# A change to a kernel

A Trainium2 kernel in Tile for eight cores. Each change is traced through the code before it is run; then its result is given, and at the end why.

## The inputs

From the reference program:

~~~python
kernel_name = 'mk_recurrent_d1_jaxref_r8_2ecb94'
~~~

The reference program's inputs, by name, type and shape, before any split over the cores:

~~~text
L0_attn_hidden_states: bfloat16 [8, 512, 256]
L0_attn_q_a_w: bfloat16 [192, 256]
L0_attn_q_a_ln_w: bfloat16 [192]
L0_attn_q_b_w: bfloat16 [3072, 192]
L0_attn_kv_a_w: bfloat16 [128, 256]
L0_attn_kv_a_ln_w: bfloat16 [64]
L0_attn_kv_b_w: bfloat16 [4096, 64]
L0_attn_o_w: bfloat16 [256, 2048]
L0_ffn_w1: bfloat16 [8, 256, 1024]
L0_ffn_b1: bfloat16 [8, 1024]
L0_ffn_w2: bfloat16 [8, 1024, 256]
L0_ffn_b2: bfloat16 [8, 256]
~~~

## The kernel

This version passes the check below. Lines that stand in the diff are not repeated here, as marked.

~~~python
import ml_dtypes
import numpy as np
import concourse.bass as bass
from concourse import mybir
G8 = [list(range(8))]
CORES = ("core_a", "core_b", "hbm")
BF = mybir.dt.bfloat16
FH = mybir.dt.float16
F32 = mybir.dt.float32
ACT = mybir.ActivationFunctionType
ALU = mybir.AluOpType
AX = mybir.AxisListType
NEG = -1.0e30
def input_shard_spec():
    return {
        "L0_attn_hidden_states": (CORES, None, None),
        "L0_attn_q_b_w": (CORES, None),
        "L0_attn_kv_b_w": (CORES, None),
        "L0_attn_o_w": (None, CORES),
        "L0_ffn_w1": (CORES, None, None),
        "L0_ffn_b1": (CORES, None),
        "L0_ffn_w2": (CORES, None, None),
        "L0_ffn_b2": (CORES, None),
    }
def _tables():
    inv = 1.0 / 10000.0 ** (np.arange(0, 64, 2, dtype=np.float64) / 64)
    ang = np.outer(inv, np.arange(512))
    return np.concatenate([np.tile(np.cos(ang), (4, 1)), np.tile(np.sin(ang), (4, 1))], 1).astype(np.float16)
def _merge(*lists):
    keyed = [((k + 0.5) / len(l), i, k, f) for i, l in enumerate(lists) for k, f in enumerate(l)]
    for _, _, _, f in sorted(keyed, key=lambda e: e[:3]):
        f()
def kernel(tc, ins, outs):
    nc = tc.nc
    with (
        tc.sbuf_pool(name="sb", bufs=1) as sb,
        tc.sbuf_pool(name="wk", bufs=2) as wk,
        tc.psum_pool(name="pg", bufs=2) as pg,
        tc.psum_pool(name="pst", bufs=2) as pst,
        tc.psum_pool(name="po", bufs=2) as po,
        tc.manual_schedule(),
    ):
        _body(tc, nc, ins, outs[0], sb, wk, pg, pst, po)
def _body(tc, nc, ins, out, sb, wk, pg, pst, po):
    x = ins["L0_attn_hidden_states"]
    qaw, qln, qbw = ins["L0_attn_q_a_w"], ins["L0_attn_q_a_ln_w"], ins["L0_attn_q_b_w"]
    kvaw, kvln, kvbw = ins["L0_attn_kv_a_w"], ins["L0_attn_kv_a_ln_w"], ins["L0_attn_kv_b_w"]
    ow = ins["L0_attn_o_w"]
    w1, b1, w2, b2 = ins["L0_ffn_w1"], ins["L0_ffn_b1"], ins["L0_ffn_w2"], ins["L0_ffn_b2"]
    V, S, T, P = nc.vector, nc.scalar, nc.tensor, nc.gpsimd
    const = nc.inline_tensor(_tables(), name="consts")
    g_send = nc.dram_tensor("g_send", [8, 64 * 256], BF)
    g_recv = nc.dram_tensor("g_recv", [8, 64 * 256], BF)
    xs = sb.tile([128, 4, 256], BF, name="xs")
    qb_n = sb.tile([128, 2, 192], BF, name="qb_n")
    qb_r = sb.tile([128, 192], BF, name="qb_r")
    kvb = sb.tile([128, 4, 64], BF, name="kvb")
    owt = sb.tile([128, 2, 256], BF, name="owt")
# ... lines 59 to 70 stand in the diff
    nc.scalar.dma_start(out=qb_n[:], in_=qbv[:, 0:128, :].rearrange("h d q -> d h q"))
    nc.sync.dma_start(out=xs[:, 2:4, :], in_=xv[:, 2:4, :])
    nc.scalar.dma_start(out=kvb[:], in_=kvbw.rearrange("(s d) c -> d s c", d=128))
    nc.sync.dma_start(out=qb_r[0:64, :], in_=qbv[0, 128:192, :])
    nc.sync.dma_start(out=qb_r[64:128, :], in_=qbv[1, 128:192, :])
# ... lines 76 to 132 stand in the diff
    pw = pst.tile([128, 2, 512], F32, name="st_w", tag="st_")
    for h in range(2):
# ... lines 135 to 197 stand in the diff
    pkk = pst.tile([128, 2, 512], F32, name="st_k", tag="st_")
    for i in range(2):
        for c in range(2):
            T.matmul(pkk[:, i, :], lhsT=kvT[:, c, 128 * i : 128 * i + 128], rhs=xT[:, :, c, :], start=c == 0, stop=c == 1)
    pqq = pst.tile([128, 2, 512], F32, name="st_qa", tag="st_")
# ... lines 203 to 394 stand in the diff
~~~

## The check

Each version is built for the chip and then run in the instruction-level simulator with its race detector on. The run must end, and the outputs must be finite and agree with the reference within bounds. A version can fail by a data race, a semaphore race, a deadlock, NaN or inf, wrong values, a read of memory that it has not written, or a refusal by the build. The simulator fills memory that was never written with NaN and refuses most reads of bytes that still belong to an earlier tile. Tile gives a tile its slot at its first write; tiles of one tag take their slots in the order in which the code first writes them, while other ready work may be reordered; a deadlock over slots is found when the kernel is built. The race detector takes semaphore waits and drains, with what follows from them, as order. Queue order serves between TensorE's matmuls and transposes, except in the row-tile case below; on another engine it does not order a compute instruction's write after an earlier compute instruction's read, whatever the distance. It also counts as data races, when nothing orders them, two engines on one PSUM bank and 32-partition quadrant, reads included; two matmuls from different row tiles of one tiling mode into one bank and quadrant; and two Pool instructions in which different Q7 cores both read or both write the same 16 partitions, the cores being counted from each operand's start partition. A wait on an engine's compute instruction covers its earlier compute instructions. Most reads of SBUF or PSUM bytes last written under another tensor's name are refused, padding included.

## Change 1, to the kernel above

~~~diff
--- before.py
+++ after.py
@@ -59,12 +59,39 @@
     qa = sb.tile([128, 2, 256], BF, name="qa")
     kva = sb.tile([128, 256], BF, name="kva")
     vec = sb.tile([16, 128], BF, name="vec")
-    b2b = sb.tile([128, 256], BF, name="b2b")
+    b2z = sb.tile([128, 256], BF, name="b2z")
     w1t = sb.tile([128, 2, 1024], BF, name="w1t")
     w2t = sb.tile([128, 8, 256], BF, name="w2t")
     cs = sb.tile([128, 1024], FH, name="cs")
     cos, sin = cs[:, 0:512], cs[:, 512:1024]
+    epsln = sb.tile([128, 1], F32, name="epsln")
+    epsrm = sb.tile([128, 1], F32, name="epsrm")
+    lnsc = sb.tile([128, 1], F32, name="lnsc")
+    identB = sb.tile([128, 128], BF, name="identB")
+    ident = sb.tile([128, 128], FH, name="identH")
+    mask = sb.tile([128, 512], BF, name="mask")
+    row0 = sb.tile([128, 128], BF, name="row0")
+    o192 = sb.tile([128, 2, 128], FH, name="o192")
+    o64 = sb.tile([128, 128], FH, name="o64")
+    EWa = sb.tile([128, 8, 256], FH, name="EWa")
+    EWb = sb.tile([128, 8, 256], FH, name="EWb")
+    EWo = sb.tile([128, 8, 256], FH, name="EWo")
     S.preload_act_table_set("natural_log_exp_and_others")
+    V.memset(identB[:], 1.0)
+    V.memset(b2z[:], 0.0)
+    V.memset(epsln[:], 1e-5)
+    V.memset(epsrm[:], 1e-6)
+    V.memset(lnsc[:], float(-0.5 * np.log(192.0)))
+    V.memset(mask[:], 0.0)
+    V.memset(o192[:], 1.0 / 192)
+    V.memset(o192[64:128, 1, :], 0.0)
+    V.memset(o64[:], 1.0 / 64)
+    V.memset(o64[64:128, :], 0.0)
+    V.memset(row0[:], 0.0)
+    V.memset(row0[0:1, :], 1.0)
+    P.affine_select(identB[:], identB[:], [[-1, 128]], ALU.is_equal, 0.0, base=0, channel_multiplier=1)
+    P.tensor_copy(ident[:], identB[:])
+    P.affine_select(mask[:, 384:512], mask[:, 384:512], [[-1, 128]], ALU.is_ge, NEG, base=0, channel_multiplier=1)
     xv = x[0].rearrange("(t p) f -> p t f", p=128)
     qbv = qbw.rearrange("(h d) q -> h d q", h=2)
     nc.sync.dma_start(out=xs[:, 0:2, :], in_=xv[:, 0:2, :])
@@ -76,57 +103,26 @@
     nc.scalar.dma_start(out=qa[:, 0, :], in_=qaw[0:128, :])
     nc.scalar.dma_start(out=qa[0:64, 1, :], in_=qaw[128:192, :])
     nc.sync.dma_start(out=kva[:], in_=kvaw[:, :])
-    nc.scalar.dma_start(out=owt[:], in_=ow.rearrange("(c p) d -> p c d", p=128))
     nc.sync.dma_start(out=vec[0:8, :], in_=b1[0].rearrange("(a b) -> a b", a=8))
     nc.sync.dma_start(out=vec[8:11, 0:64], in_=qln.rearrange("(a b) -> a b", a=3))
     nc.sync.dma_start(out=vec[11:12, 0:64], in_=kvln[:].unsqueeze(0))
     nc.sync.dma_start(out=cs[:], in_=const[:, :])
     nc.sync.dma_start(out=w1t[:], in_=w1[0].rearrange("(c p) f -> p c f", p=128))
-    nc.sync.dma_start(out=b2b[:], in_=b2[0:1, :].broadcast_to([128, 256]))
+    nc.sync.dma_start(out=b2z[0:1, :], in_=b2[0:1, :])
     nc.sync.dma_start(out=w2t[:], in_=w2[0].rearrange("(c p) f -> p c f", p=128))
-    epsln = sb.tile([128, 1], F32, name="epsln")
-    epsrm = sb.tile([128, 1], F32, name="epsrm")
-    lnsc = sb.tile([128, 1], F32, name="lnsc")
-    identB = sb.tile([128, 128], BF, name="identB")
-    ident = sb.tile([128, 128], FH, name="identH")
-    mask = sb.tile([128, 512], BF, name="mask")
-    triT = sb.tile([128, 128], BF, name="triT")
-    sel = sb.tile([128, 16, 128], FH, name="sel")
-    o192 = sb.tile([128, 2, 128], FH, name="o192")
-    o64 = sb.tile([128, 128], FH, name="o64")
-    EWa = sb.tile([128, 8, 256], FH, name="EWa")
-    EWb = sb.tile([128, 8, 256], FH, name="EWb")
-    EWo = sb.tile([128, 8, 256], FH, name="EWo")
-    V.memset(identB[:], 1.0)
-    P.affine_select(identB[:], identB[:], [[-1, 128]], ALU.is_equal, 0.0, base=0, channel_multiplier=1)
-    V.memset(sel[:], 1.0)
-    P.tensor_copy(ident[:], identB[:])
-    P.affine_select(sel[:], sel[:], [[-1, 16], [0, 128]], ALU.is_equal, 0.0, base=0, channel_multiplier=1)
-    V.memset(epsln[:], 1e-5)
-    V.memset(epsrm[:], 1e-6)
-    V.memset(lnsc[:], float(-0.5 * np.log(192.0)))
-    V.memset(mask[:], 0.0)
-    V.memset(triT[:], 0.0)
-    V.memset(o192[:], 1.0 / 192)
-    V.memset(o192[64:128, 1, :], 0.0)
-    V.memset(o64[:], 1.0 / 64)
-    V.memset(o64[64:128, :], 0.0)
-    V.memset(EWb[64:128, :, :], 0.0)
-    P.affine_select(mask[:, 384:512], mask[:, 384:512], [[-1, 128]], ALU.is_ge, NEG, base=0, channel_multiplier=1)
-    P.affine_select(triT[:], triT[:], [[1, 128]], ALU.is_ge, NEG, base=0, channel_multiplier=-1)
+    nc.sync.dma_start(out=owt[:], in_=ow.rearrange("(c p) d -> p c d", p=128))
     xn = sb.tile([128, 4, 256], FH, name="xn")
     xT = sb.tile([128, 8, 2, 64], FH, name="xT")
     xF = sb.tile([128, 8, 2, 64], FH, name="xF")
     mv = sb.tile([128, 4, 2], F32, name="mv")
     rs = sb.tile([128, 4], F32, name="rs")
+    st = sb.tile([128, 4, 6], F32, name="st")
     for t in range(4):
-        st = wk.tile([128, 6], F32, name="st")
-        V.bn_stats(st[:], xs[:, t, :])
-        V.bn_aggr(mv[:, t, :], st[:])
+        V.bn_stats(st[:, t, :], xs[:, t, :])
+    for t in range(4):
+        V.bn_aggr(mv[:, t, :], st[:, t, :])
     S.activation(rs[:], mv[:, :, 1], ACT.Ln, bias=epsln[:])
     S.activation(rs[:], rs[:], ACT.Exp, scale=-0.5)
-    for t in range(4):
-        V.tensor_scalar(xn[:, t, :], xs[:, t, :], mv[:, t, 0:1], rs[:, t : t + 1], ALU.subtract, ALU.mult)
     WGa = sb.tile([128, 256], FH, name="WGa")
     WGb = sb.tile([64, 256], FH, name="WGb")
     WGo = sb.tile([128, 256], FH, name="WGo")
@@ -135,63 +131,49 @@
         T.matmul(pw[:, 0, 64 * h : 64 * h + 64], lhsT=qb_n[:, h, 0:128], rhs=kvb[:, 2 * h, :], start=True, stop=True)
     for h in range(2):
         T.matmul(pw[0:64, 0, 128 + 64 * h : 192 + 64 * h], lhsT=qb_n[:, h, 128:192], rhs=kvb[:, 2 * h, :], start=True, stop=True)
-    S.copy(WGa[:, 0:128], pw[:, 0, 0:128])
-    S.copy(WGb[:, 0:128], pw[0:64, 0, 128:256])
     pr = pg.tile([128, 1024], BF, name="gb", tag="g")
     T.transpose(pr[:, 0:128], qb_r[:, 0:128], identB[:])
     T.transpose(pr[0:64, 128:256], qb_r[:, 128:192], identB[:])
+    for t in range(4):
+        V.tensor_scalar(xn[:, t, :], xs[:, t, :], mv[:, t, 0:1], rs[:, t : t + 1], ALU.subtract, ALU.mult)
+    S.copy(WGa[:, 0:128], pw[:, 0, 0:128])
+    S.copy(WGb[:, 0:128], pw[0:64, 0, 128:256])
     for dst, src in ((WGa[:, 128:256], pr[:, 0:128]), (WGb[:, 128:256], pr[0:64, 128:256])):
         S.copy(dst.rearrange("p (a h j) -> p h a j", a=2, h=2), src.rearrange("p (h a j) -> p h a j", h=2, a=2))
-    for c in range(2):
-        px = po.tile([128, 1024], FH, name="o_x", tag="o")
-        for t in range(4):
-            T.transpose(px[:, 128 * t : 128 * t + 128], xn[:, t, 128 * c : 128 * c + 128], ident[:])
-        V.tensor_copy(xT[:, :, c, :], px[:, 0:512].rearrange("p (s f) -> p s f", s=8))
-    pt = pg.tile([128, 1024], BF, name="gb2", tag="g")
-    for h in range(2):
-        for c in range(2):
-            T.transpose(pt[:, 256 * h + 128 * c : 256 * h + 128 * c + 128], owt[:, c, 128 * h : 128 * h + 128], identB[:])
-    owT = sb.tile([128, 2, 256], BF, name="owT")
-    S.copy(owT[:].rearrange("p a b -> p (a b)"), pt[:, 0:512])
-    pwo = pst.tile([128, 2, 512], F32, name="st_wo", tag="st_")
-    for h in range(2):
-        T.matmul(pwo[64 * h : 64 * h + 64, 0, 0:256], lhsT=kvb[:, 2 * h + 1, :], rhs=owT[:, h, :], start=True, stop=True)
-    S.activation(WGo[:], pwo[:, 0, 0:256], ACT.Copy, scale=0.5)
-    fold = "p s c f -> p s (c f)"
-    with tc.collective(replica_groups=G8, shared_outs=[EWa[:], EWb[:], EWo[:], xF[:]], sems=3) as cc:
-        r0, r1, r2 = cc.sems
-        gather = "R p f -> S p R f"
-        n0 = cc.remote_dma_broadcast_einops(EWa[:], WGa[:], remote_sem=r0, repeat=gather)
-        n0 += cc.remote_dma_broadcast_einops(EWb[0:64], WGb[:], remote_sem=r0, repeat=gather)
-        n1 = cc.remote_dma_broadcast_einops(xF[:].rearrange(fold), xT[:].rearrange(fold), remote_sem=r1, rearrange="R p S f -> S p R f")
-        n2 = cc.remote_dma_broadcast_einops(EWo[:], WGo[:], remote_sem=r2, repeat=gather)
-        cc.wait_inc(r1, n1, acquire=[xF[:]])
-        cc.wait_inc(r0, n0, acquire=[EWa[:], EWb[:]])
-        cc.wait_inc(r2, n2, acquire=[EWo[:]])
     qaT = sb.tile([128, 2, 256], FH, name="qaT")
     kvT = sb.tile([128, 2, 256], FH, name="kvT")
     pk = pg.tile([128, 1024], BF, name="gb5", tag="g")
     for c in range(2):
         T.transpose(pk[:, 128 * c : 128 * c + 128], kva[:, 128 * c : 128 * c + 128], identB[:])
+    for c in range(2):
+        T.transpose(pk[:, 512 + 192 * c : 512 + 192 * c + 128], qa[:, 0, 128 * c : 128 * c + 128], identB[:])
+        T.transpose(pk[:, 512 + 192 * c + 128 : 512 + 192 * c + 192], qa[0:64, 1, 128 * c : 128 * c + 128], identB[0:64, 0:64])
+    pxs = []
+    for c in range(2):
+        px = po.tile([128, 1024], FH, name="o_x", tag="o")
+        pxs.append(px)
+        for t in range(4):
+            T.transpose(px[:, 128 * t : 128 * t + 128], xn[:, t, 128 * c : 128 * c + 128], ident[:])
+    V.tensor_copy(xT[:, :, 0, :], pxs[0][:, 0:512].rearrange("p (s f) -> p s f", s=8))
+    V.tensor_copy(xT[:, :, 1, :], pxs[1][:, 0:512].rearrange("p (s f) -> p s f", s=8))
     pkv = pk[:, 0:256].rearrange("p (c f) -> p c f", c=2)
     V.tensor_copy(kvT[:, :, 0:128], pkv)
     V.tensor_copy(kvT[:, :, 128:192], pkv[:, :, 0:64])
     V.tensor_scalar(kvT[:, :, 192:224], pkv[:, :, 96:128], -1.0, None, ALU.mult)
     V.tensor_copy(kvT[:, :, 224:256], pkv[:, :, 64:96])
-    pq = pg.tile([128, 1024], BF, name="gb4", tag="g")
-    for c in range(2):
-        T.transpose(pq[:, 192 * c : 192 * c + 128], qa[:, 0, 128 * c : 128 * c + 128], identB[:])
-        T.transpose(pq[:, 192 * c + 128 : 192 * c + 192], qa[0:64, 1, 128 * c : 128 * c + 128], identB[0:64, 0:64])
-    pqv = pq[:, 0:384].rearrange("p (c f) -> p c f", c=2)
+    pqv = pk[:, 512:896].rearrange("p (c f) -> p c f", c=2)
     S.copy(qaT[:, :, 0:192], pqv)
     S.copy(qaT[:, :, 192:256], pqv[:, :, 128:192])
-    pv = pg.tile([128, 512], F32, name="gv", tag="g")
-    T.matmul(pv[:, 0:8], lhsT=vec[0:8, :], rhs=identB[0:8, 0:8], start=True, stop=True)
-    for half, col, src in ((0, 8, 8), (1, 8, 9), (0, 9, 10), (1, 9, 10), (0, 10, 11)):
-        T.matmul(pv[64 * half : 64 * half + 64, col : col + 1], lhsT=vec[0:12, 0:64], rhs=identB[0:12, src : src + 1], start=True, stop=True)
-    vecT = sb.tile([128, 16], F32, name="vecT")
-    V.tensor_copy(vecT[:, 0:10], pv[:, 0:10])
-    V.tensor_copy(vecT[0:64, 10:11], pv[0:64, 10:11])
+    V.memset(EWb[64:128, :, :], 0.0)
+    fold = "p s c f -> p s (c f)"
+    gather = "R p f -> S p R f"
+    with tc.collective(replica_groups=G8, shared_outs=[EWa[:], EWb[:], xF[:]], sems=2) as cc:
+        r0, r1 = cc.sems
+        n0 = cc.remote_dma_broadcast_einops(EWa[:], WGa[:], remote_sem=r0, repeat=gather)
+        n0 += cc.remote_dma_broadcast_einops(EWb[0:64], WGb[:], remote_sem=r0, repeat=gather)
+        n1 = cc.remote_dma_broadcast_einops(xF[:].rearrange(fold), xT[:].rearrange(fold), remote_sem=r1, rearrange="R p S f -> S p R f")
+        cc.wait_inc(r0, n0, acquire=[EWa[:], EWb[:]])
+        cc.wait_inc(r1, n1, acquire=[xF[:]])
     KT = sb.tile([128, 512], FH, name="KT")
     CV = sb.tile([128, 4, 66], FH, name="CV")
     cq = sb.tile([128, 2, 512], FH, name="cq")
@@ -203,192 +185,220 @@
     for a in range(2):
         for c in range(2):
             T.matmul(pqq[:, a, :], lhsT=qaT[:, c, 128 * a : 128 * a + 128], rhs=xT[:, :, c, :], start=c == 0, stop=c == 1)
+    pv = pg.tile([128, 512], F32, name="gv", tag="g")
+    T.matmul(pv[:, 0:8], lhsT=vec[0:8, :], rhs=identB[0:8, 0:8], start=True, stop=True)
+    for half, col, src in ((0, 8, 8), (1, 8, 9), (0, 9, 10), (1, 9, 10), (0, 10, 11)):
+        T.matmul(pv[64 * half : 64 * half + 64, col : col + 1], lhsT=vec[0:12, 0:64], rhs=identB[0:12, src : src + 1], start=True, stop=True)
+    vecT = sb.tile([128, 16], F32, name="vecT")
+    V.tensor_copy(vecT[:, 0:10], pv[:, 0:10])
+    V.tensor_copy(vecT[0:64, 10:11], pv[0:64, 10:11])
+    tk = wk.tile([128, 2, 512], FH, name="tk")
+    V.tensor_tensor(tk[64:128, 0, :], pkk[64:128, 0, :], cos[64:128, :], ALU.mult)
+    V.tensor_tensor(tk[64:128, 1, :], pkk[64:128, 1, :], sin[64:128, :], ALU.mult)
     sqk = wk.tile([128, 512], FH, name="sqk")
     S.activation(sqk[:], pkk[:, 0, :], ACT.Square)
     sqq = wk.tile([128, 2, 512], FH, name="sqq")
     S.activation(sqq[:], pqq[:], ACT.Square)
-    pss = pg.tile([128, 512], F32, name="g7", tag="g")
+    psq = po.tile([128, 512], F32, name="o_q", tag="o")
+    pss = po.tile([128, 512], F32, name="o_k", tag="o")
     T.matmul(pss[:], lhsT=o64[:], rhs=sqk[:], start=True, stop=True)
-    psq = pg.tile([128, 512], F32, name="g9", tag="g")
     for a in range(2):
         T.matmul(psq[:], lhsT=o192[:, a, :], rhs=sqq[:, a, :], start=a == 0, stop=a == 1)
     rk = wk.tile([128, 512], F32, name="rk")
+    rq = wk.tile([128, 512], F32, name="rq")
     S.activation(rk[0:64, :], pss[0:64, :], ACT.Ln, bias=epsrm[0:64])
     S.activation(rk[0:64, :], rk[0:64, :], ACT.Exp, scale=-0.5)
-    rq = wk.tile([128, 512], F32, name="rq")
     S.activation(rq[:], psq[:], ACT.Ln, bias=epsrm[:])
     S.activation(rq[:], rq[:], ACT.Exp, scale=-0.5, bias=lnsc[:])
-    tk = wk.tile([128, 2, 512], FH, name="tk")
-    V.tensor_tensor(tk[64:128, 0, :], pkk[64:128, 0, :], cos[64:128, :], ALU.mult)
-    V.tensor_tensor(tk[64:128, 1, :], pkk[64:128, 1, :], sin[64:128, :], ALU.mult)
     V.tensor_tensor(KT[64:128, :], tk[64:128, 0, :], tk[64:128, 1, :], ALU.add)
     V.scalar_tensor_tensor(KT[0:64, :], pkk[0:64, 0, :], vecT[0:64, 10:11], rk[0:64, :], ALU.mult, ALU.mult)
     for a in range(2):
         V.scalar_tensor_tensor(cq[:, a, :], pqq[:, a, :], vecT[:, 8 + a : 9 + a], rq[:], ALU.mult, ALU.mult)
     V.memset(CV[:, :, 64:66], 1.0)
-    hT = sb.tile([128, 8, 512], BF, name="hT")
-    g2 = sb.tile([128, 4, 256], BF, name="g2")
-    yb = sb.tile([128, 4, 256], BF, name="yb")
-    yt = sb.tile([128, 4, 256], BF, name="yt")
-    for f in range(8):
-        if f % 2 == 0:
-            ph = pst.tile([128, 2, 512], F32, name="st_h", tag="st_")
-        for c in range(2):
-            T.matmul(ph[:, f % 2, :], lhsT=w1t[:, c, 128 * f : 128 * f + 128], rhs=xF[:, :, c, :], start=c == 0, stop=c == 1)
-        S.activation(hT[:, f, :], ph[:, f % 2, :], ACT.Gelu, bias=vecT[:, f : f + 1])
-    pcv = pg.tile([128, 4, 64], FH, name="gb8", tag="g")
-    for j in range(4):
-        T.transpose(pcv[:, j, :], KT[0:64, 128 * j : 128 * j + 128], ident[0:64, 0:64])
-    V.tensor_copy(CV[:, :, 0:64], pcv[:])
-    pf = pst.tile([128, 2, 512], F32, name="st_b", tag="st_")
-    for i in range(4):
-        pfi = pf[:, i // 2, 256 * (i % 2) : 256 * (i % 2) + 256]
-        for f in range(8):
-            T.matmul(pfi, lhsT=hT[:, f, 128 * i : 128 * i + 128], rhs=w2t[:, f, :], start=f == 0, stop=f == 7)
-        V.tensor_tensor(yb[:, i, :], pfi, b2b[:], ALU.add)
-    S.activation(yt[:], yb[:], ACT.Tanh, scale=0.5)
-    V.scalar_tensor_tensor(g2[:], yt[:], 1.0, yb[:], ALU.add, ALU.mult)
-    nc.sync.dma_start(out=g_send[:, :].rearrange("(b s) (c f) -> (s c) b f", s=2, c=64), in_=g2[:])
-    with tc.collective(replica_groups=G8, shared_outs=[g_recv[:, :]], sems=1) as cc:
-        (r,) = cc.sems
-        n = cc.remote_dma_broadcast_einops(
-            g_recv[:, :].rearrange("s c -> (s c)"), g_send[:, :].rearrange("s c -> (s c)"),
-            remote_sem=r, rearrange="R (S c) -> S (R c)")
-        cc.wait_inc(r, n, acquire=[g_recv[:, :]])
-    gg = sb.tile([128, 4, 256], BF, name="gg")
-    Q = sb.tile([128, 16, 512], FH, name="Q")
     EWx = sb.tile([128, 2, 2, 8, 64], FH, name="EWx")
     for a, E in enumerate((EWa, EWb)):
         V.tensor_copy(EWx[:, a].rearrange("p k r f -> p r k f"), E[:, :, 128:256].rearrange("p r (k f) -> p r k f", k=2))
+    def values():
+        pcv = pg.tile([128, 4, 64], FH, name="gb8", tag="g")
+        for j in range(4):
+            T.transpose(pcv[:, j, :], KT[0:64, 128 * j : 128 * j + 128], ident[0:64, 0:64])
+        V.tensor_copy(CV[:, :, 0:64], pcv[:])
+    owT = sb.tile([128, 2, 256], BF, name="owT")
+    def out_weights():
+        pt = pg.tile([128, 1024], BF, name="gb2", tag="g")
+        for h in range(2):
+            for c in range(2):
+                T.transpose(pt[:, 256 * h + 128 * c : 256 * h + 128 * c + 128], owt[:, c, 128 * h : 128 * h + 128], identB[:])
+        V.tensor_copy(owT[:].rearrange("p a b -> p (a b)"), pt[:, 0:512])
+    def out_weights2():
+        pwo = pg.tile([128, 512], F32, name="gwo", tag="g")
+        for h in range(2):
+            T.matmul(pwo[64 * h : 64 * h + 64, 0:256], lhsT=kvb[:, 2 * h + 1, :], rhs=owT[:, h, :], start=True, stop=True)
+        V.tensor_scalar(WGo[:], pwo[:, 0:256], 0.5, None, ALU.mult)
+        with tc.collective(replica_groups=G8, shared_outs=[EWo[:]], sems=1) as cc:
+            (r,) = cc.sems
+            n = cc.remote_dma_broadcast_einops(EWo[:], WGo[:], remote_sem=r, repeat=gather)
+            cc.wait_inc(r, n, acquire=[EWo[:]])
+    hT = sb.tile([128, 8, 512], BF, name="hT")
+    g2 = sb.tile([128, 4, 256], BF, name="g2")
+    yt = sb.tile([128, 4, 256], BF, name="yt")
+    gg = sb.tile([128, 4, 256], BF, name="gg")
+    def ffn1(f):
+        def go():
+            ph = pg.tile([128, 512], F32, name="g_h", tag="g")
+            for c in range(2):
+                T.matmul(ph[:], lhsT=w1t[:, c, 128 * f : 128 * f + 128], rhs=xF[:, :, c, :], start=c == 0, stop=c == 1)
+            S.activation(hT[:, f, :], ph[:], ACT.Gelu, bias=vecT[:, f : f + 1])
+        return go
+    def ffn2(k):
+        def go():
+            pf = po.tile([128, 512], F32, name="o_f", tag="o")
+            for i in range(2):
+                pfi = pf[:, 256 * i : 256 * i + 256]
+                T.matmul(pfi, lhsT=row0[:], rhs=b2z[:], start=True, stop=False)
+                for f in range(8):
+                    T.matmul(pfi, lhsT=hT[:, f, 256 * k + 128 * i : 256 * k + 128 * i + 128], rhs=w2t[:, f, :], start=False, stop=f == 7)
+            yk = yt[:, 2 * k : 2 * k + 2, :].rearrange("p a b -> p (a b)")
+            S.activation(yk, pf[:], ACT.Tanh, scale=0.5)
+            V.scalar_tensor_tensor(g2[:, 2 * k : 2 * k + 2, :].rearrange("p a b -> p (a b)"), yk, 1.0, pf[:], ALU.add, ALU.mult)
+        return go
+    def send_gate():
+        nc.sync.dma_start(out=g_send[:, :].rearrange("(b s) (c f) -> (s c) b f", s=2, c=64), in_=g2[:])
+        with tc.collective(replica_groups=G8, shared_outs=[g_recv[:, :]], sems=1) as cc:
+            (r,) = cc.sems
+            n = cc.remote_dma_broadcast_einops(
+                g_recv[:, :].rearrange("s c -> (s c)"), g_send[:, :].rearrange("s c -> (s c)"),
+                remote_sem=r, rearrange="R (S c) -> S (R c)")
+            cc.wait_inc(r, n, acquire=[g_recv[:, :]])
+    Q = sb.tile([128, 16, 512], FH, name="Q")
+    ropes = [sb.tile([128, 2, 2, 512], FH, name="ropes%d" % k) for k in range(2)]
     def project(dst, w):
         for a in range(2):
             T.matmul(dst, lhsT=w(a), rhs=cq[:, a, :], start=a == 0, stop=a == 1)
-    def queries(G):
-        pab = pst.tile([128, 2, 512], F32, name="st_q", tag="st_")
-        for k in range(2):
-            project(pab[:, k, :], lambda a: EWx[:, a, k, 2 * G : 2 * G + 2, :].rearrange("p r f -> p (r f)"))
-        ab = wk.tile([128, 2, 512], FH, name="ab")
-        S.copy(ab[:], pab[:])
-        pn = pst.tile([128, 2, 512], F32, name="st_n", tag="st_")
-        for k in range(2):
-            project(pn[:, k, :], lambda a: (EWa, EWb)[a][:, 2 * G + k, 0:128])
-        tt = wk.tile([128, 4, 512], FH, name="tt")
-        o12 = wk.tile([128, 2, 512], FH, name="o12")
-        V.tensor_tensor(tt[:, 0:2, :], ab[:], cos.unsqueeze(1).broadcast_to([128, 2, 512]), ALU.mult)
-        V.tensor_tensor(tt[:, 2:4, :], ab[:], sin.unsqueeze(1).broadcast_to([128, 2, 512]), ALU.mult)
-        V.tensor_tensor(o12[:, 0, :], tt[:, 0, :], tt[:, 3, :], ALU.subtract)
-        V.tensor_tensor(o12[:, 1, :], tt[:, 1, :], tt[:, 2, :], ALU.add)
-        for hh in range(4):
+    def rope(G):
+        def go():
+            pab = pst.tile([128, 2, 512], F32, name="st_q", tag="st_")
             for k in range(2):
-                nc.sync.dma_start(out=Q[64 + 32 * k : 96 + 32 * k, 4 * G + hh, :], in_=o12[32 * hh : 32 * hh + 32, k, :])
-        Qv = Q[:, 4 * G : 4 * G + 4, :].rearrange("p (r h) q -> p r h q", h=2)
-        S.copy(Qv[0:64, :, 0, :], pn[0:64, :, :])
-        V.tensor_copy(Qv[0:64, :, 1, :], pn[64:128, :, :])
-    ms, mTs, PTs, OTs = {}, {}, {}, {}
-    def f_max(u, h):
-        t, g = u
+                project(pab[:, k, :], lambda a: EWx[:, a, k, 2 * G : 2 * G + 2, :].rearrange("p r f -> p (r f)"))
+            ab = wk.tile([128, 2, 512], FH, name="ab")
+            S.copy(ab[:], pab[:])
+            tt = wk.tile([128, 4, 512], FH, name="tt")
+            o12 = ropes[G // 2][:, :, G % 2, :]
+            V.tensor_tensor(tt[:, 0:2, :], ab[:], cos.unsqueeze(1).broadcast_to([128, 2, 512]), ALU.mult)
+            V.tensor_tensor(tt[:, 2:4, :], ab[:], sin.unsqueeze(1).broadcast_to([128, 2, 512]), ALU.mult)
+            V.tensor_tensor(o12[:, 0, :], tt[:, 0, :], tt[:, 3, :], ALU.subtract)
+            V.tensor_tensor(o12[:, 1, :], tt[:, 1, :], tt[:, 2, :], ALU.add)
+        return go
+    def place(k2):
+        def go():
+            Qg = Q[:].rearrange("p (g h) q -> p g h q", h=4)
+            for hh in range(4):
+                for k in range(2):
+                    nc.sync.dma_start(out=Qg[64 + 32 * k : 96 + 32 * k, 2 * k2 : 2 * k2 + 2, hh, :], in_=ropes[k2][32 * hh : 32 * hh + 32, k, :, :])
+        return go
+    def nope(G):
+        def go():
+            pn = pst.tile([128, 2, 512], F32, name="st_n", tag="st_")
+            for k in range(2):
+                project(pn[:, k, :], lambda a: (EWa, EWb)[a][:, 2 * G + k, 0:128])
+            Qv = Q[:, 4 * G : 4 * G + 4, :].rearrange("p (r h) q -> p r h q", h=2)
+            S.copy(Qv[0:64, :, 0, :], pn[0:64, :, :])
+            V.tensor_copy(Qv[0:64, :, 1, :], pn[64:128, :, :])
+        return go
+    items = [(t, p) for t in (3, 2, 1, 0) for p in range(8)]
+    sc, pr_, pts, os_ = {}, {}, {}, {}
+    def s_max(n):
+        t, p = items[n]
         kn = 128 * (t + 1)
-        def go():
-            if h == 0:
-                m = ms[u] = wk.tile([128, 128], F32, name="m")
-                V.memset(m[:], 0.0)
-            m = ms[u]
-            H = 8 * g + h
-            pS = pg.tile([128, 512], F32, name="g11", tag="g")
-            T.matmul(pS[:, 0:kn], lhsT=Q[:, H, 128 * t : 128 * t + 128], rhs=KT[:, 0:kn], start=True, stop=True)
-            junk = wk.tile([128, 512], BF, name="junk")
-            V.tensor_tensor_reduce(junk[:, 0:kn], pS[:, 0:kn], mask[:, 512 - kn : 512], 1.0, -3.0e38, ALU.add, ALU.max, m[:, H : H + 1])
-        return go
-    def f_mt(u):
-        def go():
-            nm = wk.tile([128, 128], FH, name="nm")
-            V.tensor_scalar(nm[:], ms[u][:], -1.0, None, ALU.mult)
-            pm = po.tile([128, 1024], FH, name="o5", tag="o")
-            T.transpose(pm[:, 0:128], nm[:], ident[:])
-            mT = mTs[u] = wk.tile([128, 128], FH, name="mT")
-            V.tensor_copy(mT[:], pm[:, 0:128])
-        return go
-    def f_exp(u, j):
-        t, g = u
-        st = {}
-        def bank(b):
-            def go():
-                if b == 0:
-                    st["p"] = pst.tile([128, 2, 512], F32, name="st_s", tag="st_")
-                if j == t and b == 0:
-                    PTs[u] = wk.tile([128, 4, 8, 128], FH, name="PT")
-                pT = st["p"]
-                h0 = 8 * g + 4 * b
-                T.matmul(pT[:, b, :], lhsT=KT[:, 128 * j : 128 * j + 128], rhs=Q[:, h0 : h0 + 4, 128 * t : 128 * t + 128], start=True, stop=False)
-                if j == t:
-                    T.matmul(pT[:, b, :], lhsT=identB[:], rhs=triT[:].unsqueeze(1).broadcast_to([128, 4, 128]), start=False, stop=False)
-                for h in range(4):
-                    T.matmul(pT[:, b, 128 * h : 128 * h + 128], lhsT=sel[:, h0 + h, :], rhs=mTs[u][:], start=False, stop=h == 3)
-                if b == 1:
-                    S.activation(PTs[u][:, j, :, :].rearrange("p h q -> p (h q)"), pT[:].rearrange("p b q -> p (b q)"), ACT.Exp)
-            return go
-        return [bank(0), bank(1)]
-    def f_pv(u, g4):
-        t, g = u
-        st = {}
-        def part(k):
-            def go():
-                if g4 == 0 and k == 0:
-                    st_ = OTs.setdefault(u, {})
-                    st_["O"] = wk.tile([128, 8, 64], FH, name="O")
-                    st_["rc"] = wk.tile([128, 8], F32, name="rc")
-                if k == 0:
-                    st["p"] = po.tile([128, 4, 66], F32, name="o6", tag="o")
-                pO = st["p"]
-                for h in (2 * k, 2 * k + 1):
-                    for j in range(t + 1):
-                        T.matmul(pO[:, h, :], lhsT=PTs[u][:, j, 4 * g4 + h, :], rhs=CV[:, j, :], start=j == 0, stop=j == t)
-                if k == 1:
-                    O, rc = OTs[u]["O"], OTs[u]["rc"]
-                    hs = slice(4 * g4, 4 * g4 + 4)
-                    V.reciprocal(rc[:, hs], pO[:, :, 64])
-                    V.tensor_tensor(O[:, hs, :], pO[:, :, 0:64], rc[:, hs].unsqueeze(2).broadcast_to([128, 4, 64]), ALU.mult)
-            return go
-        return [part(0), part(1)]
-    def f_ot(u):
-        def go():
-            O = OTs[u]["O"]
-            OT = OTs[u]["OT"] = wk.tile([128, 4, 128], FH, name="OT", bufs=3)
-            pOT = po.tile([128, 8, 128], FH, name="o7", tag="o")
-            for r in range(4):
-                T.transpose(pOT[:, r, :], O[:, 2 * r : 2 * r + 2, :].rearrange("p a c -> p (a c)"), ident[:])
-            V.tensor_copy(OT[:], pOT[:, 0:4, :])
-        return go
-    def f_y(t):
-        def go():
-            pY = po.tile([128, 512], F32, name="o8", tag="o")
-            for r in range(8):
-                T.matmul(pY[:, 0:256], lhsT=OTs[t, r // 4]["OT"][:, r % 4, :], rhs=EWo[:, r, :], start=r == 0, stop=r == 7)
-            ys = wk.tile([128, 256], F32, name="ys")
-            yo = sb.tile([128, 256], BF, name="yo%d" % t)
-            V.tensor_tensor(ys[:], pY[:, 0:256], gg[:, t, :], ALU.mult)
-            V.tensor_tensor(yo[:], ys[:], xs[:, t, :], ALU.add)
-            ya = sb.tile([128, 8, 256], BF, name="ya%d" % t)
-            with tc.collective(replica_groups=G8, shared_outs=[ya[:]], sems=1) as cc:
-                (r_,) = cc.sems
-                n = cc.remote_dma_broadcast_einops(ya[:], yo[:], remote_sem=r_, repeat="R p f -> S p R f")
-                cc.wait_inc(r_, n, acquire=[ya[:]])
-            nc.sync.dma_start(out=out[:, 128 * t : 128 * t + 128, :].rearrange("b p f -> p b f"), in_=ya[:])
-        return go
-    units = [(t, g) for t in (3, 2, 1, 0) for g in range(2)]
-    def maxes(u):
-        return [f_max(u, h) for h in range(8)] + [f_mt(u)]
-    for G in range(4):
-        queries(G)
+        pS = pst.tile([128, 2, 512], F32, name="st_s", tag="st_")
+        neg = wk.tile([128, 2, 512], F32, name="neg", bufs=3)
+        nm = wk.tile([128, 2], F32, name="nm", bufs=3)
+        sc[n] = (neg, nm)
+        for i in range(2):
+            T.matmul(pS[:, i, 0:kn], lhsT=Q[:, 2 * p + i, 128 * t : 128 * t + 128], rhs=KT[:, 0:kn], start=True, stop=True)
+        for i in range(2):
+            V.tensor_tensor_reduce(neg[:, i, 0:kn], pS[:, i, 0:kn], mask[:, 512 - kn : 512], -1.0, 3.0e38, ALU.add, ALU.min, nm[:, i : i + 1])
+    def s_exp(n):
+        t, p = items[n]
+        kn = 128 * (t + 1)
+        neg, nm = sc.pop(n)
+        pp = pr_[n] = wk.tile([128, 2, 512], FH, name="pp", bufs=3)
+        for i in range(2):
+            S.activation(pp[:, i, 0:kn], neg[:, i, 0:kn], ACT.Exp, scale=-1.0, bias=nm[:, i : i + 1])
+    def s_tr(n):
+        t, p = items[n]
+        pp = pr_.pop(n)
+        w = 128 * (t + 1)
+        ptp = pg.tile([128, 1024], FH, name="g_t", tag="g")
+        for i in range(2):
+            for j in range(t + 1):
+                T.transpose(ptp[:, i * w + 128 * j : i * w + 128 * j + 128], pp[:, i, 128 * j : 128 * j + 128], ident[:])
+        pt_ = pts[n] = wk.tile([128, 1024], FH, name="pt_", bufs=3)
+        if n % 3 == 2:
+            S.copy(pt_[:, 0 : 2 * w], ptp[:, 0 : 2 * w])
+        else:
+            V.tensor_copy(pt_[:, 0 : 2 * w], ptp[:, 0 : 2 * w])
+    def s_pv(n):
+        t, p = items[n]
+        w = 128 * (t + 1)
+        pt_ = pts.pop(n)
+        if p % 2 == 0:
+            os_["p"] = po.tile([128, 4, 66], F32, name="o6", tag="o")
+        if p % 4 == 0:
+            os_["O"] = wk.tile([128, 8, 64], FH, name="O")
+            os_["rc"] = wk.tile([128, 8], F32, name="rc")
+        pO, O, rc = os_["p"], os_["O"], os_["rc"]
+        for i in range(2):
+            for j in range(t + 1):
+                T.matmul(pO[:, 2 * (p % 2) + i, :], lhsT=pt_[:, i * w + 128 * j : i * w + 128 * j + 128], rhs=CV[:, j, :], start=j == 0, stop=j == t)
+        if p % 2 == 1:
+            hs = slice(4 * (p // 2 % 2), 4 * (p // 2 % 2) + 4)
+            V.reciprocal(rc[:, hs], pO[:, :, 64])
+            V.tensor_tensor(O[:, hs, :], pO[:, :, 0:64], rc[:, hs].unsqueeze(2).broadcast_to([128, 4, 64]), ALU.mult)
+    def s_out(n):
+        t, p = items[n]
+        if p % 4 != 3:
+            return
+        half = p // 4
+        O = os_["O"]
+        OT = os_["OT%d" % half] = wk.tile([128, 4, 128], FH, name="OT", bufs=3)
+        pOT = po.tile([128, 8, 128], FH, name="o7", tag="o")
+        for r in range(4):
+            T.transpose(pOT[:, r, :], O[:, 2 * r : 2 * r + 2, :].rearrange("p a c -> p (a c)"), ident[:])
+        S.copy(OT[:], pOT[:, 0:4, :])
+        if half == 0:
+            return
+        pY = po.tile([128, 512], F32, name="o8", tag="o")
+        for r in range(8):
+            T.matmul(pY[:, 0:256], lhsT=os_["OT%d" % (r // 4)][:, r % 4, :], rhs=EWo[:, r, :], start=r == 0, stop=r == 7)
+        ys = wk.tile([128, 256], F32, name="ys")
+        yo = sb.tile([128, 256], BF, name="yo%d" % t)
+        V.tensor_tensor(ys[:], pY[:, 0:256], gg[:, t, :], ALU.mult)
+        V.tensor_tensor(yo[:], ys[:], xs[:, t, :], ALU.add)
+        ya = sb.tile([128, 8, 256], BF, name="ya%d" % t)
+        with tc.collective(replica_groups=G8, shared_outs=[ya[:]], sems=1) as cc:
+            (r_,) = cc.sems
+            n_ = cc.remote_dma_broadcast_einops(ya[:], yo[:], remote_sem=r_, repeat=gather)
+            cc.wait_inc(r_, n_, acquire=[ya[:]])
+        nc.sync.dma_start(out=out[:, 128 * t : 128 * t + 128, :].rearrange("b p f -> p b f"), in_=ya[:])
+    ffn1(0)()
+    ffn1(1)()
+    values()
+    out_weights()
+    _merge([ffn1(f) for f in range(2, 8)], [rope(0), rope(1), place(0), nope(0), nope(1)])
+    out_weights2()
+    _merge([ffn2(0), ffn2(1)], [rope(2), rope(3), place(1), nope(2), nope(3)])
+    send_gate()
     nc.sync.dma_start(out=gg[:], in_=g_recv[:, :].rearrange("(t s) (c f) -> (s c) t f", s=2, c=64))
-    _merge(maxes(units[0]))
-    for i in range(len(units) + 1):
-        a = maxes(units[i + 1]) if i + 1 < len(units) else []
-        b = [f for j in range(units[i][0], -1, -1) for f in f_exp(units[i], j)] if i < len(units) else []
-        c = []
-        if i >= 1:
-            u = units[i - 1]
-            c = f_pv(u, 0) + f_pv(u, 1) + [f_ot(u)]
-            if u[1] == 1:
-                c.append(f_y(u[0]))
-        _merge(b, c, a)
+    N = len(items)
+    for n in range(N + 5):
+        if n < N:
+            s_max(n)
+        if 2 <= n < N + 2:
+            s_tr(n - 2)
+        if 1 <= n < N + 1:
+            s_exp(n - 1)
+        if 3 <= n < N + 3:
+            s_pv(n - 3)
+        if 4 <= n < N + 4:
+            s_out(n - 4)
~~~

### Trace

1. The diff, in order.
 - Hunk 1: b2b becomes b2z; the constants move to the front, triT and sel go, row0 comes. V memsets and P affine_selects are moved.
 - Hunk 2: owt moves to the end of the sync queue; only row 0 of b2z is loaded; bn_stats goes into one `st` tile.
 - Hunk 3: xn and the WGa/WGb copies are reordered. The qa transposes share `pk` (tag g). One collective with 2 semaphores replaces one with 3 semaphores and three waits.
 - Hunk 4: psq/pss move to tag o. FFN and queries become closures merged by `_merge`. EWo gets its own collective. The bias becomes a matmul of row0 and b2z.
 - Hunk 5: the attention is replaced by the stages s_max, s_exp, s_tr, s_pv and s_out over 32 items, with the Python dicts sc, pr_, pts and os_.

2. PSUM space. pg tiles are 2 KiB (1024 two-byte or 512 fp32) × 2 slots = 2 banks. pst is 4 KiB × 2 = 4 banks. po is 2 KiB × 2 = 2 banks. The total is 8 banks, all of PSUM. `pk` uses columns 0-255 and 512-895 of 1024, inside one bank. The transposes have unit step and even counts, and nothing accumulates there. SBUF growth is small: ropes is 8 KiB, neg 12, pp 6, pt_ 6, while sel and the old PT tiles go.

3. b2z and row0. `V.memset(b2z[:], 0.0)` writes all 128 rows, then the DMA writes row 0 under the same name, with an order tracked by Tile. row0 is 1.0 in row 0 and 0 elsewhere, so `T.matmul(pfi, lhsT=row0[:], rhs=b2z[:], start=True, stop=False)` puts b2 in every row. Does the second i clear the first group's bits? It does, over the whole bank, as the Trainium skill states on its PSUM page for `first_mm`. But group i=0 has had its eight matmuls by then, and the data stays. This closes.

4. g2. `V.scalar_tensor_tensor(..., yk, 1.0, pf[:], ALU.add, ALU.mult)` has one SBUF and one PSUM input, which is legal. ScalarE reads pf for Tanh and VectorE reads it afterwards. The V instruction also needs yk, so the two reads of that bank are ordered.

5. Collectives. EWb[64:128] is zeroed before the collective; EWb[0:64] and EWa arrive under r0, xF under r1. Each has its own semaphore and its own count n0 or n1. EWo has a collective of its own, and it is read only in s_out. No crossing of counts is seen.

6. Setup PSUM slots. Tag o: px0 and px1 are drained by two V copies, then pss and psq take the two slots, and then pf. Tag g: pr, pk, pv, then g_h twice, gb8, gb2 and so on; each is drained by one copy before a third is needed. Tag st_: pw, pkk, pqq, st_q. No cycle appears.

7. Queries. rope(0) and rope(1) write `ropes[0][:, :, 0 and 1, :]`, and place(0) follows them, since `_merge` keeps the order in each list. The DMA shapes are [32, 2, 512] on both sides, partitions 64-95 and 96-127. nope writes rows 0-63 of Q. Every element of Q for 16 heads is written before s_max.

8. Scores. For n=0, t=3 and kn=512: neg = -(S + mask) and nm = min(neg) = -max. s_exp gives exp(-neg + nm) = exp(S + mask - max), which is right. For t=0, kn=128 and the mask slice is 384:512, the triangle. s_tr places i*w + 128*j, at most 512+384+128 = 1024. s_pv reads the same columns. The arithmetic closes.

9. Stage order by hand. At iteration n the loop calls s_max(n), s_tr(n-2), s_exp(n-1), s_pv(n-3), s_out(n-4).
 - s_exp(m) runs at iteration m+1 and s_tr(m) at m+2, so pr_[m] exists.
 - s_pv(m) runs at m+3, so pts[m] exists. The pops match: sc, pr_ and pts are keyed by n.
 - The three-slot tags neg, nm, pp and pt_ hold at most two live tiles.

10. os_ is not keyed by n. Is `os_["O"]` still the right tile when s_out reads it? s_pv(m) runs at iteration m+3 and s_out(m) at m+4, after s_pv(m+1) of that same iteration. s_out acts for p = 3 and p = 7.
 - Iteration 3: s_pv(0), p=0, makes O tile A and rc.
 - Iteration 4: s_pv(1), p=1, writes A[:, 0:4, :]. s_out(0) returns.
 - Iteration 6: s_pv(3), p=3, writes A[:, 4:8, :]. s_out(2) returns.
 - Iteration 7: s_pv(4), p=4. `if p % 4 == 0: os_["O"] = wk.tile([128, 8, 64], FH, name="O")` binds a fresh tile B. Only matmuls into pO follow, because `if p % 2 == 1` is false for p=4. Then s_out(3), p=3, passes its test and takes `O = os_["O"]`, which is B.
 - `T.transpose(pOT[:, r, :], O[:, 2 * r : 2 * r + 2, :]...` reads B[:, 0:8, :].

11. Who writes B before that read? B's first write is the `V.tensor_tensor(O[:, hs, :], ...)` of s_pv(5), at iteration 8, and its second that of s_pv(7), at iteration 10. Both come later in the code than the transposes of iteration 7, so the read cannot depend on them; the later write is ordered after the read instead. Nothing else is written under the name of B. The tag O has two slots, A in one, and B has had no write at all by then, so it has not even received its slot.

12. Middle and last trips. Iteration 11: s_pv(8), p=0 of t=2, binds tile C, then s_out(7) reads C, again unwritten. The same holds at every p=3 or p=7 except the last: at iteration 35, `3 <= n < N + 3` is false for n = 35, so s_out(31) reads its own tile. Seven of eight OT tiles are made from a tile that no instruction has written.

13. Other names in os_. `os_["p"]` is read only inside s_pv, in the same even/odd pair, so it is safe. OT0 and OT1 are separate keys. Tag o in the tail: pO of the next pair holds one slot, while pOT and then pY use the other, pOT being drained by `S.copy(OT[:], pOT[:, 0:4, :])`. That gives no slot cycle by itself.

14. Weighing. The setup, FFN and score stages close. The fault of steps 10 and 11 lies in the order of calls and holds on every schedule: at iteration 7 s_out(3) transposes tile B, whose first write comes an iteration later. The forecast is a refused read of memory never written. NaN in the output or a stop over an unplaced tile are lesser possibilities of the same fault.

Verdict before the run: it reads memory that it has not written, or goes out of bounds (chance of passing: 3 in 100).

### Result

The version produced NaN or inf.

~~~text
concourse.bass_interp.WorkerFailure: Worker process crashed during simulation: 1 (exit code 1), 2 (exit code 1), 3 (exit code 1), 4 (exit code 1), 5 (exit code 1), 6 (exit code 1), 7 (exit code 1), 8 (exit code 1)
Worker 1 raised bass_rust.NonfiniteError: o7_685 has 65536 nan elements, 100%
(The other workers' errors are in this exception's `raised`, and on stderr.)
~~~

## Trying a fix

Steps 10 and 11 found it: `s_out(3)` transposes unwritten tile B. `o7_685` is `pOT`; its 65536 NaN elements are 128 x 4 x 128, the part read by `S.copy`. The repair must keep tile A reachable, so `O` is keyed by group `n // 4`.

~~~diff
--- before.py
+++ after.py
@@ -346,7 +346,7 @@
             os_["p"] = po.tile([128, 4, 66], F32, name="o6", tag="o")
         if p % 4 == 0:
-            os_["O"] = wk.tile([128, 8, 64], FH, name="O")
+            os_["O", n // 4] = wk.tile([128, 8, 64], FH, name="O")
             os_["rc"] = wk.tile([128, 8], F32, name="rc")
-        pO, O, rc = os_["p"], os_["O"], os_["rc"]
+        pO, O, rc = os_["p"], os_["O", n // 4], os_["rc"]
         for i in range(2):
             for j in range(t + 1):
@@ -361,5 +361,5 @@
             return
         half = p // 4
-        O = os_["O"]
+        O = os_["O", n // 4]
         OT = os_["OT%d" % half] = wk.tile([128, 4, 128], FH, name="OT", bufs=3)
         pOT = po.tile([128, 8, 128], FH, name="o7", tag="o")
~~~

Items 0 to 3 share key 0 and items 4 to 7 key 1, so `s_out(3)` reads A after both its writes. B is first written at iteration 8, and C at iteration 12, after A's transposes, so two slots suffice. No tile or PSUM use is added, and the build already placed this order. The risk left is wrong values or a race in the new score stages or the output collectives, which the NaN hid. Chance of passing: 82 in 100.

The patched version passed the check.

The pass confirms that keying `O` by `n // 4` removes the NaN stop, and that no second fault lay behind it in the check; the patched version was not run on a chip. The patch cures the fault: each `s_out` reads the tile that its own group's `s_pv` wrote. It gives up none of the change, and the order of calls stays. The single run tested the three edits together, none of them alone.

## Why change 1 failed

The deciding rule is from the code: the read must use the tile that its own p = 0 or p = 4 trip made. The replaced kernel did so with `OTs[u]["O"]`, keyed by unit. `rc` may stay unkeyed, since only `s_pv` reads it.

On a chip (not run) the code shows harm too: seven of the eight OT tiles would be made from bytes that are not their attention output.

The trace in hindsight. The cause was reached; the form was not quite: step 14's "a refused read of memory never written" was in the run a NaN stop, which that step listed as a lesser possibility. Steps 9 and 10 decided it, by placing `s_out(m)` after `s_pv(m+1)` in one iteration. Step 6's "each is drained by one copy" is false: `pk` is read by six instructions (four V into `kvT`, two S into `qaT`), `pr` and `pv` by two each. The slot finding still holds, as the patched version built and ran. Step 11's "has not even received its slot" rests on the check's rule that a slot comes with the first write; the message does not show the placement. Step 1's "Hunk 5" does not exist: the diff has four hunks, and the attention stages are in the fourth. No second fault was named, and the patched version passed.

To carry over. When a software-pipelined loop keeps tile handles in a dictionary, run one iteration by hand and check whether an earlier-called stage of the next item rebinds a key before a later-called stage of the previous item reads it.
